# A change to a kernel

A Trainium2 kernel in Tile for eight cores. Each change is traced through the code before it is run; then its result is given, and at the end why.

## The inputs

From the reference program:

~~~python
kernel_name = 'mk_flamingo_gated_d1_seqx_r8_6d6b5d'
~~~

The reference program's inputs, by name, type and shape, before any split over the cores:

~~~text
x: bfloat16 [4, 256, 256]
ctx_1024: bfloat16 [4, 256, 128]
g_xattn: bfloat16 [1]
g_ffn: bfloat16 [1]
L0_xattn_Wq: bfloat16 [128, 128]
L0_xattn_bq: bfloat16 [128]
L0_xattn_Wk: bfloat16 [128, 128]
L0_xattn_bk: bfloat16 [128]
L0_ffn_rw1: bfloat16 [256, 128]
L0_ffn_rw2: bfloat16 [128, 8]
L0_ffn_w1: bfloat16 [8, 256, 1024]
L0_ffn_b1: bfloat16 [8, 1024]
L0_ffn_w2: bfloat16 [8, 1024, 256]
L0_ffn_b2: bfloat16 [8, 256]
~~~

## The kernel

This version passes the check below.

~~~python
from concourse import bass, mybir
from concourse.libnrt import (
    TRN2_NUM_CORES_PER_NODE,
    PhysicalAddress,
    get_dma_mask_from_physical,
    logical_to_physical_core_id,
)
from concourse.masks import make_identity
BF = mybir.dt.bfloat16
F32 = mybir.dt.float32
U32 = mybir.dt.uint32
FR = mybir.dt.float32r
ACTF = mybir.ActivationFunctionType
ALU = mybir.AluOpType
AX = mybir.AxisListType
ENG = mybir.EngineType
def input_shard_spec():
    ab = ("core_a", "core_b")
    return {
        "x": (ab, None, None),
        "ctx_1024": (ab, None, None),
        "L0_ffn_w1": ("hbm", None, None),
        "L0_ffn_b1": ("hbm", None),
        "L0_ffn_w2": ("hbm", None, None),
        "L0_ffn_b2": ("hbm", None),
    }
def kernel(tc, ins, outs):
    nc = tc.nc
    x, ctx, out = ins["x"], ins["ctx_1024"], outs[0]
    wq, wk, bq = ins["L0_xattn_Wq"], ins["L0_xattn_Wk"], ins["L0_xattn_bq"]
    rw1, rw2 = ins["L0_ffn_rw1"], ins["L0_ffn_rw2"]
    w1, b1, w2, b2 = ins["L0_ffn_w1"], ins["L0_ffn_b1"], ins["L0_ffn_w2"], ins["L0_ffn_b2"]
    NE, NCH, LAG = 4, 8, 3
    with (
        tc.sbuf_pool(name="const", bufs=1) as cp,
        tc.sbuf_pool(name="work", bufs=2) as wp,
        tc.psum_pool(name="ps", bufs=1) as pp,
        tc.manual_schedule(engines={ENG.PE, ENG.DVE, ENG.Activation, ENG.SP, ENG.Pool}),
    ):
        def ps(shape, dt, tag, bufs):
            return pp.tile(shape, dt, name=tag, tag=tag, bufs=bufs)
        def misc(shape, dt=F32):
            return ps(shape, dt, "m", 2)
        def half(shape=(128, 256), dt=F32):
            return ps(list(shape), dt, "s1", 3)
        def bank(shape, dt=F32):
            return ps(shape, dt, "y", 2)
        def load(q, shape, name, src):
            t = cp.tile(shape, BF, name=name)
            q.dma_start(out=t[:], in_=src)
            return t
        ctx_sb = load(nc.sync, [128, 2, 128], "ctx_sb", ctx[0].rearrange("(t p) c -> p t c", p=128))
        wq_sb = load(nc.scalar, [128, 128], "wq_sb", wq[:, :])
        wk_sb = load(nc.gpsimd, [128, 128], "wk_sb", wk[:, :])
        b1_sb = load(nc.gpsimd, [32, 128], "b1_sb", b1[:, :].rearrange("e (c p) -> (e c) p", p=128))
        nc.scalar.preload_act_table_set("gelu_and_others")
        x_sb = load(nc.sync, [128, 2, 256], "x_sb", x[0].rearrange("(t p) d -> p t d", p=128))
        bq_sb = load(nc.sync, [128, 1], "bq_sb", bq[:].rearrange("(p o) -> p o", o=1))
        par = nc.vector.partition_id() % 2
        w1_all = cp.tile([128, NE, 2, 1024], BF, name="w1_all")
        w1_sb = [w1_all[:, e] for e in range(NE)]
        w2_sb = [cp.tile([128, 8, 256], BF, name=f"w2_sb{e}") for e in range(NE)]
        def ld1(e, lo=0, hi=1024):
            nc.sync.dma_start(out=w1_sb[e][:, :, lo:hi], in_=w1[e, :, lo:hi].rearrange("(h p) i -> p h i", p=128))
        def ld2(e, lo=0, hi=8):
            nc.sync.dma_start(out=w2_sb[e][:, lo:hi], in_=w2[e, lo * 128:hi * 128].rearrange("(c p) d -> p c d", p=128))
        ld2(0, 0, 4)
        ld2(0, 4, 8)
        for e in range(1, NE):
            ld2(e)
        ld1(0, 0, 512)
        rw1_sb = load(nc.sync, [128, 2, 128], "rw1_sb", rw1[:, :].rearrange("(h p) r -> p h r", p=128))
        ld1(0, 512, 1024)
        ld1(1)
        nc.sync.dma_start(out=w1_all[:, 2:4].rearrange("p e h i -> p (e h) i"), in_=w1[2:4].rearrange("e (h p) i -> p (e h) i", p=128))
        zero = cp.tile([128, 256], BF, name="zero")
        nc.vector.memset(zero[:], 0.0)
        identf = cp.tile([128, 128], F32, name="identf")
        make_identity(nc, identf[:])
        gx_sb = load(nc.gpsimd, [128, 1], "gx_sb", ins["g_xattn"][:].partition_broadcast(128))
        nhalf = cp.tile([128, 2], F32, name="nhalf")
        nc.gpsimd.memset(nhalf[:], -0.5)
        eps = cp.tile([128, 1], F32, name="eps")
        nc.gpsimd.memset(eps[:], 1e-5)
        ones = cp.tile([128, 128], BF, name="ones")
        nc.gpsimd.memset(ones[:], 1.0)
        iota8 = cp.tile([128, 8], F32, name="iota8")
        nc.gpsimd.iota(iota8[:], pattern=[[1, 8]], base=0, channel_multiplier=0, allow_small_or_imprecise_dtypes=True)
        gf_sb = load(nc.gpsimd, [128, 1], "gf_sb", ins["g_ffn"][:].partition_broadcast(128))
        b2_sb = cp.tile([128, 128], BF, name="b2_sb")
        nc.gpsimd.memset(b2_sb[:], 0.0)
        nc.gpsimd.dma_start(out=b2_sb[0:8, :], in_=b2[:, :].rearrange("e (h p) -> (e h) p", p=128))
        rw2_sb = load(nc.gpsimd, [128, 8], "rw2_sb", rw2[:, :])
        ident = cp.tile([128, 128], BF, name="ident")
        nc.vector.tensor_copy(ident[:], identf[:])
        identr = cp.tile([128, 128], FR, name="identr")
        nc.vector.tensor_copy(identr[:], identf[:])
        nident2 = cp.tile([128, 2, 128], FR, name="nident2")
        nc.vector.tensor_scalar(nident2[:], identf[:].unsqueeze(1).to_broadcast([128, 2, 128]), -1.0, None, op0=ALU.mult)
        m6 = cp.tile([128, 2, 128], BF, name="m6")
        mask = cp.tile([128, 2, 8], BF, name="mask")
        cT = cp.tile([128, 2, 128], BF, name="cT")
        ct_bank = ps([128, 512], F32, "ct", 1)
        dm = ct_bank[:, 256:512]
        def warm(n, w=256):
            for _ in range(n):
                nc.tensor.matmul(dm[:, 0:w], lhsT=zero[:, 0:128], rhs=zero[:, 0:w], start=True, stop=True)
        warm(5)
        tr = misc([128, 256], BF)
        for t in range(2):
            nc.tensor.transpose(tr[:, t * 128:(t + 1) * 128], ctx_sb[:, t, :], ident[:])
        warm(1, 128)
        a_ps = misc([128, 256])
        nc.tensor.matmul(a_ps[:, 0:128], lhsT=wq_sb[:], rhs=wk_sb[:], start=True, stop=True)
        ctxT = cp.tile([128, 256], FR, name="ctxT")
        nc.vector.tensor_copy(ctxT[:], tr[:])
        a_sb = cp.tile([128, 128], FR, name="a_sb")
        nc.scalar.copy(a_sb[:], a_ps[:, 0:128])
        warm(1)
        bt_ps = half([128, 32], BF)
        nc.tensor.transpose(bt_ps[:], b1_sb[:], ident[0:32, 0:32])
        qb_ps = half([128, 1])
        nc.tensor.matmul(qb_ps[:], lhsT=wk_sb[:], rhs=bq_sb[:], start=True, stop=True)
        qb = cp.tile([128, 1], F32, name="qb")
        gb1 = cp.tile([128, 32], BF, name="gb1")
        nc.scalar.activation(gb1[:], bt_ps[:], ACTF.Gelu)
        b1T = cp.tile([128, 32], F32, name="b1T")
        nc.scalar.copy(b1T[:], bt_ps[:])
        tg = cp.tile([128, 2], F32, name="tg")
        nc.scalar.preload_act_table_set("natural_log_exp_and_others")
        nc.scalar.activation(tg[:, 0:1], gx_sb[:], ACTF.Exp, scale=2.0)
        q_ps = misc([128, 256])
        nc.tensor.matmul(q_ps[:], lhsT=a_sb[:], rhs=ctxT[:], start=True, stop=True)
        warm(3)
        mv1 = cp.tile([128, 2, 2], F32, name="mv1")
        st1 = cp.tile([128, 2, 6], F32, name="st1")
        nc.vector.bn_stats(st1[:, 0, :], x_sb[:, 0, :])
        nc.vector.tensor_copy(qb[:], qb_ps[:])
        nc.vector.bn_stats(st1[:, 1, :], x_sb[:, 1, :])
        qT = [cp.tile([128, 128], FR, name=f"qT{i}") for i in range(2)]
        for i in range(2):
            nc.vector.tensor_scalar(qT[i][:], q_ps[:, i * 128:(i + 1) * 128], qb[:], None, op0=ALU.add)
        en = []
        for i in range(2):
            e_ps = half()
            nc.tensor.matmul(e_ps[:], lhsT=qT[i][:], rhs=ctxT[:], start=True, stop=True)
            en.append(e_ps)
        cT_ps = ct_bank[:, 0:8].rearrange("p (h e) -> p h e", h=2)
        def cprime(e, hs=(0, 1), lo=0, hi=NCH):
            for h in hs:
                for c in range(lo, hi):
                    nc.tensor.matmul(cT_ps[:, h, e:e + 1], lhsT=w2_sb[e][:, c, h * 128:(h + 1) * 128], rhs=gb1[:, e * NCH + c:e * NCH + c + 1], start=c == 0, stop=c == NCH - 1)
        warm(4)
        rs1 = cp.tile([128, 2], F32, name="rs1")
        nms = cp.tile([128, 1], F32, name="nms")
        for t in range(2):
            nc.vector.bn_aggr(mv1[:, t, :], st1[:, t, :])
        nc.vector.tensor_scalar(rs1[:], mv1[:, :, 1], 1e-5, None, op0=ALU.add)
        negm = cp.tile([128, 2], F32, name="negm")
        for i in range(2):
            nc.vector.tensor_reduce(negm[:, i:i + 1], en[i][:], axis=AX.X, op=ALU.max, negate=True)
        nc.gpsimd.tensor_tensor(rs1[:], rs1[:], nhalf[:], op=ALU.pow)
        nc.gpsimd.tensor_scalar(nms[:], mv1[:, 0, 0:1], rs1[:, 0:1], -1.0, op0=ALU.mult, op1=ALU.mult)
        for tile in (m6, cT):
            nc.gpsimd.memset(tile[:], 0.0)
        every = [cp.tile([128, 8, w], BF, name=f"every{i}") for i, w in enumerate((256, 128, 128))]
        flags_all = cp.tile([128, 8, 8], F32, name="flags_all")
        rw1r = cp.tile([128, 2, 128], FR, name="rw1r")
        xs = [cp.tile([128, 256], FR, name=f"xs{t}") for t in range(2)]
        iotal = cp.tile([128, 4], F32, name="iotal")
        att = [cp.tile([128, 256], FR, name=f"att{i}") for i in range(2)]
        z = [cp.tile([128, 1], F32, name=f"z{i}") for i in range(2)]
        dz = [cp.tile([128, 128], FR, name=f"dz{i}") for i in range(2)]
        attT = cp.tile([128, 2, 256], FR, name="attT")
        xnT = [cp.tile([128, 2, 128], FR, name=f"xnT{t}") for t in range(2)]
        for i in range(2):
            nc.scalar.activation(att[i][:], en[i][:], ACTF.Exp, bias=negm[:, i:i + 1], accum_out=z[i][:])
        nc.scalar.activation(xs[0][:], x_sb[:, 0, :], ACTF.Identity, bias=nms[:], scale=rs1[:, 0:1])
        nc.vector.tensor_scalar(tg[:, 0:1], tg[:, 0:1], 1.0, None, op0=ALU.add)
        nc.vector.tensor_scalar(xs[1][:], x_sb[:, 1, :], mv1[:, 1, 0:1], rs1[:, 1:2], op0=ALU.subtract, op1=ALU.mult)
        nc.vector.reciprocal(z[0][:], z[0][:])
        nc.vector.reciprocal(tg[:, 0:1], tg[:, 0:1])
        nc.vector.tensor_scalar(dz[0][:], identr[:], z[0][:], None, op0=ALU.mult)
        nc.vector.reciprocal(z[1][:], z[1][:])
        nc.vector.tensor_scalar(tg[:, 0:1], tg[:, 0:1], -2.0, 1.0, op0=ALU.mult, op1=ALU.add)
        nc.vector.tensor_scalar(dz[1][:], identr[:], z[1][:], None, op0=ALU.mult)
        x2_ps = [bank([128, 256]) for _ in range(2)]
        for t in range(2):
            nc.tensor.matmul(x2_ps[t][:], lhsT=ident[:], rhs=x_sb[:, t, :], start=True, stop=False)
        cprime(0, (0,))
        warm(2)
        at_ps, xt_ps = [], []
        def att_transpose(i):
            q = half([128, 2, 128])
            p = [q[:, 0], half([128, 128])[:] if i else q[:, 1]]
            for j in range(2):
                nc.tensor.matmul(p[j], lhsT=att[i][:, j * 128:(j + 1) * 128], rhs=dz[i][:], start=True, stop=True)
            at_ps.append([q, p])
        def x_transpose(t):
            p = misc([128, 2, 128], FR)
            for j in range(2):
                nc.tensor.transpose(p[:, j, :], xs[t][:, j * 128:(j + 1) * 128], identr[:])
            xt_ps[t] = p
        xt_ps = {}
        x_transpose(1)
        cprime(0, (1,))
        att_transpose(0)
        att_transpose(1)
        x_transpose(0)
        cprime(1)
        nc.vector.tensor_scalar(xnT[1][:], xt_ps[1][:], tg[:, 0:1], None, op0=ALU.mult)
        nc.scalar.copy(attT[:, :, 0:128], at_ps[0][0][:])
        nc.vector.tensor_copy(attT[:, 0, 128:256], at_ps[1][1][0])
        nc.scalar.copy(attT[:, 1, 128:256], at_ps[1][1][1])
        nc.scalar.activation(xnT[0][:], xt_ps[0][:], ACTF.Copy, scale=tg[:, 0:1])
        t_ps = {1: misc([128, 2, 128])}
        def x2_rows(t):
            for j in range(2):
                nc.tensor.matmul(x2_ps[t][:], lhsT=xnT[t][:, j, :], rhs=attT[:, j, :], start=False, stop=j == 1)
        def x2_cols(h):
            for j in range(2):
                nc.tensor.matmul(t_ps[1][:, h, :], lhsT=attT[:, j, h * 128:(h + 1) * 128], rhs=xnT[1][:, j, :], start=False, stop=False)
        x2_rows(1)
        for h in range(2):
            nc.tensor.matmul(t_ps[1][:, h, :], lhsT=x_sb[:, 1, h * 128:(h + 1) * 128], rhs=ident[:], start=h == 0, stop=False)
        x2_rows(0)
        for h in range(2):
            x2_cols(h)
        warm(1)
        b2T = ct_bank[:, 8:16].rearrange("p (e h) -> p h e", h=2)
        cprime(2, (0,))
        nc.vector.tensor_copy(iotal[:], iota8[:, bass.ds(par * 4, 4)])
        acc = [cp.tile([128, 256], F32, name=f"acc{t}") for t in range(2)]
        x2c = cp.tile([128, 256], FR, name="x2c")
        mean1 = cp.tile([128, 128], FR, name="mean1")
        rsr = [cp.tile([128, 1], FR, name=f"rsr{t}") for t in range(2)]
        xn2T = cp.tile([128, 2, 256], BF, name="xn2T")
        xn2Ts = [xn2T[:, :, t * 128:(t + 1) * 128] for t in range(2)]
        xn2Tr = cp.tile([128, 2, 256], FR, name="xn2Tr")
        mv, rsb = {}, {}
        def stats(t):
            st = wp.tile([128, 6], F32, name="st", tag="st")
            nc.vector.bn_stats(st[:], x2_ps[t][:])
            return st
        def variance(t, st):
            m = wp.tile([128, 2], F32, name="mv", tag="mv")
            nc.vector.bn_aggr(m[:], st[:])
            nc.scalar.activation(rsr[t][:], m[:, 1:2], ACTF.Ln, bias=eps[:])
            return m
        m = variance(1, stats(1))
        st = stats(0)
        nc.vector.tensor_copy(mean1[:], m[:, 0:1].to_broadcast([128, 128]))
        m = variance(0, st)
        nc.vector.tensor_scalar(x2c[:], x2_ps[0][:], m[:, 0:1], None, op0=ALU.subtract)
        def spread(t):
            p = half([128, 128])
            nc.tensor.matmul(p[:], lhsT=rsr[t][:].to_broadcast([128, 128]), rhs=identr[:], start=True, stop=True)
            rsb[t] = cp.tile([128, 128], F32, name=f"rsb{t}")
            nc.scalar.activation(rsb[t][:], p[:], ACTF.Exp, scale=-0.5)
        def scaled(dst, t):
            nc.vector.tensor_tensor(dst[:, :, t * 128:(t + 1) * 128], t_ps[t][:], rsb[t][:].unsqueeze(1).to_broadcast([128, 2, 128]), op=ALU.mult)
        spread(1)
        nc.tensor.matmul(t_ps[1][:], lhsT=mean1[:], rhs=nident2[:], start=False, stop=True)
        cprime(2, (1,), 0, 4)
        spread(0)
        cprime(2, (1,), 4)
        cprime(3, (0,), 0, 4)
        t_ps[0] = misc([128, 2, 128], FR)
        for h in range(2):
            nc.tensor.transpose(t_ps[0][:, h, :], x2c[:, h * 128:(h + 1) * 128], identr[:])
        cprime(3, (0,), 4)
        cprime(3, (1,), 0, 4)
        nc.scalar.preload_act_table_set("gelu_and_others")
        nc.gpsimd.tensor_copy(rw1r[:], rw1_sb[:])
        nc.gpsimd.memset(flags_all[:], 0.0)
        for ev in every:
            nc.gpsimd.memset(ev[:, 1:8, :], 0.0)
        for t in (1, 0):
            for dst in (xn2T, xn2Tr):
                scaled(dst, t)
        hT = {}
        def gelu(e, c, s):
            t = wp.tile([128, 256], BF, name="hT", tag="hT", bufs=32)
            nc.scalar.activation(t[:], s[:], ACTF.Gelu, bias=b1T[:, e * NCH + c:e * NCH + c + 1])
            hT[e, c] = t
        def up(e, c):
            s = dm if c % 4 == 3 else misc([128, 256]) if (e, c) == (0, 4) else half()
            for h in range(2):
                nc.tensor.matmul(s[:], lhsT=w1_sb[e][:, h, c * 128:(c + 1) * 128], rhs=xn2T[:, h, :], start=h == 0, stop=h == 1)
            gelu(e, c, s)
        def up_first():
            cprime(3, (1,), 4)
            ss = [*(half() for _ in range(3)), dm]
            for t in (1, 0):
                if not t:
                    nc.tensor.matmul(ct_bank[:, 8:16], lhsT=b2_sb[:], rhs=ident[:, 0:8], start=True, stop=True)
                for c in range(4):
                    for h in range(2):
                        nc.tensor.matmul(ss[c][:, t * 128:(t + 1) * 128], lhsT=w1_sb[0][:, h, c * 128:(c + 1) * 128], rhs=xn2Ts[t][:, h, :], start=h == 0, stop=h == 1)
            router1()
            for t in range(2):
                nc.vector.tensor_scalar(acc[t][:], x2_ps[t][:], 0.5, None, op0=ALU.mult)
            nc.vector.tensor_copy(cT[:, :, 4:8], cT_ps)
            nc.vector.tensor_tensor(cT[:, :, 0:4], cT[:, :, 4:8], b2T, op=ALU.add)
            for c in range(4):
                gelu(0, c, ss[c])
        def c_rows():
            c_ps = misc([128, 256], BF)
            for h in range(2):
                nc.tensor.transpose(c_ps[:, h * 128:(h + 1) * 128], cT[:, h, :], ident[:])
            nc.vector.tensor_copy(c_sb[:], c_ps[:])
        ys = {}
        c_sb = cp.tile([128, 256], BF, name="c_sb")
        def down(e, c, t, first):
            nc.tensor.matmul(ys[e, t], lhsT=hT[e, c][:, t * 128:(t + 1) * 128], rhs=w2_sb[e][:, c, :], start=first, stop=c == NCH - 1)
        R = {}
        def router1():
            r_ps = misc([128, 256])
            for h in range(2):
                nc.tensor.matmul(r_ps[:], lhsT=rw1r[:, h, :], rhs=xn2Tr[:, h, :], start=h == 0, stop=h == 1)
            R["r"] = r_ps
        def router1b():
            hr = cp.tile([128, 256], F32, name="hr")
            r_ps = R["r"]
            nc.scalar.activation(hr[:], r_ps[:], ACTF.Gelu)
            hi = cp.tile([128, 256], BF, name="hi")
            lo = cp.tile([128, 256], BF, name="lo")
            nc.vector.tensor_copy(hi[:], hr[:])
            nc.vector.tensor_tensor(lo[:], hr[:], hi[:], op=ALU.subtract)
            R["hr"] = hi, lo
        cw = cp.tile([128, 2, 4], F32, name="cw")
        def gate():
            nc.scalar.activation(tg[:, 1:2], gf_sb[:], ACTF.Tanh)
        def router2():
            hr = R["hr"]
            l_ps = misc([128, 2, 8])
            for t in range(2):
                for i, part in enumerate(hr):
                    nc.tensor.matmul(l_ps[:, t, :], lhsT=part[:, t * 128:(t + 1) * 128], rhs=rw2_sb[:], start=i == 0, stop=i == 1)
            m8 = cp.tile([128, 2, 8], F32, name="m8")
            ix = cp.tile([128, 2, 8], U32, name="ix")
            for t in range(2):
                nc.vector.max(m8[:, t, :], l_ps[:, t, :])
            zs = cp.tile([128, 2, 8], F32, name="zs")
            nc.vector.tensor_tensor(zs[:], m8[:], m8[:, :, 0:1].to_broadcast([128, 2, 8]), op=ALU.subtract)
            nc.scalar.activation(zs[:], zs[:], ACTF.Tanh, scale=0.5)
            for t in range(2):
                nc.vector.max_index(ix[:, t, :], m8[:, t, :], l_ps[:, t, :])
            R["zs"], R["ix"] = zs, ix
        def router3():
            zs, ix = R["zs"], R["ix"]
            ixf = cp.tile([128, 2, 2], F32, name="ixf")
            nc.vector.tensor_copy(ixf[:], ix[:, :, 0:2])
            mk = mask[:].rearrange("p t (k e) -> p t k e", k=2)
            den = cp.tile([128, 2, 8], F32, name="den")
            nc.vector.tensor_scalar(den[:], zs[:], -1.0, 1.0, op0=ALU.mult, op1=ALU.add)
            nc.vector.tensor_tensor(mk, iotal[:].unsqueeze(1).unsqueeze(1).to_broadcast([128, 2, 2, 4]), ixf[:].unsqueeze(3).to_broadcast([128, 2, 2, 4]), op=ALU.is_equal)
            nc.vector.reciprocal(den[:], den[:])
            ex = cp.tile([128, 2, 8], F32, name="ex")
            nc.vector.scalar_tensor_tensor(ex[:], zs[:], 1.0, den[:], op0=ALU.add, op1=ALU.mult)
            zz = cp.tile([128, 2, 1], F32, name="zz")
            nc.vector.tensor_reduce(zz[:], ex[:], axis=AX.X, op=ALU.add)
            mw = cp.tile([128, 2, 2, 4], F32, name="mw")
            nc.vector.tensor_tensor(mw[:], mk, ex[:, :, 0:2].unsqueeze(3).to_broadcast([128, 2, 2, 4]), op=ALU.mult)
            nc.vector.reciprocal(zz[:], zz[:])
            nc.vector.tensor_tensor(cw[:], mw[:, :, 0, :], mw[:, :, 1, :], op=ALU.add)
            nc.vector.scalar_tensor_tensor(cw[:], cw[:], tg[:, 1:2], zz[:].to_broadcast([128, 2, 4]), op0=ALU.mult, op1=ALU.mult)
            w01 = cp.tile([128, 2, 2], F32, name="w01")
            R["w"] = w01, ex, zz
        cnt = cp.tile([128, 8], F32, name="cnt")
        def counts():
            n_ps = misc([128, 8])
            for t in range(2):
                nc.tensor.matmul(n_ps[:], lhsT=ones[:], rhs=mask[:, t, :], start=t == 0, stop=t == 1)
            nc.vector.tensor_copy(cnt[:], n_ps[:])
            nc.vector.tensor_scalar(m6[:, :, 4:8], cw[:], -1.0, None, op0=ALU.mult)
            w01, ex, zz = R["w"]
            nc.vector.scalar_tensor_tensor(w01[:], ex[:, :, 0:2], tg[:, 1:2], zz[:].to_broadcast([128, 2, 2]), op0=ALU.mult, op1=ALU.mult)
        m6T = cp.tile([128, 256], BF, name="m6T")
        def fold1():
            fl = cp.tile([128, 8], F32, name="fl")
            nc.vector.tensor_reduce(fl[:], flags_all[:, bass.ds(par, 4, step=2), :].rearrange("p r f -> p f r"), axis=AX.X, op=ALU.add)
            nc.vector.tensor_scalar(fl[:], fl[:], 0.0, None, op0=ALU.is_gt)
            g = cp.tile([128, 2, 2, 4], F32, name="g")
            f4 = fl[:].rearrange("p (k e) -> p k e", k=2).unsqueeze(1).to_broadcast([128, 2, 2, 4])
            nc.vector.tensor_tensor(g[:], f4, R["w"][0][:].unsqueeze(3).to_broadcast([128, 2, 2, 4]), op=ALU.mult)
            nc.vector.tensor_tensor(m6[:, :, 0:4], g[:, :, 0, :], g[:, :, 1, :], op=ALU.add)
        def fold2():
            wt_ps = misc([128, 256], BF)
            for t in range(2):
                nc.tensor.transpose(wt_ps[:, t * 128:(t + 1) * 128], m6[:, t, :], ident[:])
            nc.vector.tensor_copy(m6T[:], wt_ps[:])
        def fold3():
            for t in range(2):
                co = misc([128, 256])
                nc.tensor.matmul(co[:], lhsT=m6T[:, t * 128:(t + 1) * 128], rhs=c_sb[:], start=True, stop=True)
                nc.vector.tensor_tensor(acc[t][:], co[:], acc[t][:], op=ALU.add)
        parts = [ev[:, 0, :] for ev in every]
        def gather(dst, y, e, t, sl):
            nc.vector.scalar_tensor_tensor(dst, y, cw[:, t, e:e + 1], acc[t][:, sl], op0=ALU.mult, op1=ALU.add)
        groups = [(0, 0), (0, 1), (1, 0), (2, 0), (3, 0), (1, 1), (2, 1), (3, 1)]
        order, done = [], 0
        for g in range(NE * NCH):
            order.append(("up", g))
            while done < 64 and g != 3:
                e, c = groups[done // NCH][0], done % NCH
                if e * NCH + c > g - LAG or done >= 1.15 * (g - LAG + 1):
                    break
                order.append(("down", done))
                done += 1
        order += [("down", d) for d in range(done, 64)]
        def steps(todo):
            for kind, g in todo:
                if kind == "up":
                    if g == 0:
                        up_first()
                    elif g > 3:
                        up(g // NCH, g % NCH)
                    if g in hooks:
                        hooks[g]()
                else:
                    (e, t), c = groups[g // NCH], g % NCH
                    if c == 0:
                        ys[e, t] = bank([128, 256])[:]
                    down(e, c, t, c == 0)
                    if c == NCH - 1:
                        gather(parts[0] if e == NE - 1 else acc[t][:], ys[e, t], e, t, slice(0, 256))
        o = out[:, :, :].rearrange("b (t p) d -> t p b d", p=128)
        res = [cp.tile([128, 4, 256], BF, name=f"res{t}") for t in range(2)]
        def finish(i):
            t, lo = ((0, 0), (1, 0), (1, 128))[i]
            w = (256, 128, 128)[i]
            nc.vector.tensor_tensor(res[t][:, :, lo:lo + w], every[i][:, 0::2, :], every[i][:, 1::2, :], op=ALU.add)
            if i != 1:
                nc.sync.dma_start(out=o[t], in_=res[t][:])
        def last():
            for h in range(2):
                sl = slice(h * 128, (h + 1) * 128)
                for e, t in groups[-3:]:
                    y = half([128, 128])
                    for c in range(NCH):
                        nc.tensor.matmul(y[:], lhsT=hT[e, c][:, t * 128:(t + 1) * 128], rhs=w2_sb[e][:, c, sl], start=c == 0, stop=c == NCH - 1)
                    gather(parts[1 + h] if e == NE - 1 else acc[t][:, sl], y[:], e, t, sl)
        hooks = {4: router1b, 7: gate, 9: router2, 10: router3, 12: c_rows, 13: counts}
        split = order.index(("up", 14))
        steps(order[:split])
        with tc.collective(
            replica_groups=[list(range(8))],
            shared_outs=[*(ev[:, 1:8, :] for ev in every), flags_all[:]],
            sems=4,
        ) as cc:
            inc = cc.remote_dma_broadcast_einops(flags_all[:], cnt[:], remote_sem=cc.sems[3], repeat="R p f -> S p R f")
            cc.wait_inc(cc.sems[3], inc, acquire=[flags_all[:]])
            hooks = {22: fold1, 25: fold2, 28: fold3}
            node_cores = 4 * TRN2_NUM_CORES_PER_NODE
            def send(chunks):
                for arm in tc.SwitchCoreId([ENG.Pool], n=node_cores):
                    node = arm.node_id_4
                    rank = arm.logical % 8
                    first = arm.logical - rank
                    root = logical_to_physical_core_id(first, node)
                    pa = PhysicalAddress.from_phys(root, node_id=node)
                    if rank:
                        mask = get_dma_mask_from_physical(arm.pa.phys, root)
                        for i in chunks:
                            cc.remote_dma(
                                every[i][:, rank, :],
                                parts[i],
                                remote_sem=cc.sems[i],
                                pid=pa.pnc,
                                routing_id=pa.rid,
                                dma_engine_mask=mask,
                            )
                    else:
                        if chunks[0] == 0:
                            cc.wait_entry_barrier(synchronizes=[ev[:, 1:8, :] for ev in every])
                        total = sum(
                            get_dma_mask_from_physical(logical_to_physical_core_id(first + r, node), root).bit_count()
                            for r in range(1, 8)
                        )
                        for i in chunks:
                            cc.wait_inc(cc.sems[i], total, acquire=[every[i][:, 1:8, :]])
            cut = order.index(("down", 40))
            steps(order[split:cut])
            send((0,))
            steps(order[cut:-3 * NCH])
            last()
            finish(0)
            send((1, 2))
            finish(1)
            finish(2)
~~~

## The check

Each version is built for the chip and then run in the instruction-level simulator with its race detector on. The run must end, and the outputs must be finite and agree with the reference within bounds. A version can fail by a data race, a semaphore race, a deadlock, NaN or inf, wrong values, a read of memory that it has not written, or a refusal by the build. The simulator fills memory that was never written with NaN and refuses most reads of bytes that still belong to an earlier tile. Tile gives a tile its slot at its first write; tiles of one tag take their slots in the order in which the code first writes them, while other ready work may be reordered; a deadlock over slots is found when the kernel is built.

## Change 1, to the kernel above

~~~diff
--- before.py
+++ after.py
@@ -441,7 +441,7 @@
                     for c in range(NCH):
                         nc.tensor.matmul(y[:], lhsT=hT[e, c][:, t * 128:(t + 1) * 128], rhs=w2_sb[e][:, c, sl], start=c == 0, stop=c == NCH - 1)
                     gather(parts[1 + h] if e == NE - 1 else acc[t][:, sl], y[:], e, t, sl)
-        hooks = {4: router1b, 7: gate, 9: router2, 10: router3, 12: c_rows, 13: counts}
+        hooks = {6: router1b, 8: gate, 10: router2, 11: router3, 12: c_rows, 13: counts}
         split = order.index(("up", 14))
         steps(order[:split])
         with tc.collective(
~~~

### Trace

1. The diff has one hunk, the `hooks` dictionary used by the first `steps(order[:split])`. `router1b` moves from up 4 to up 6, `gate` from 7 to 8, `router2` from 9 to 10 and `router3` from 10 to 11; `c_rows` and `counts` stay at 12 and 13. Touched: PSUM tag "m" (2 slots), tiles `hr`, `hi`, `lo`, `tg[:, 1:2]`, `zs`, `ix`, `mask`, `cw`, and where all of these stand in the PE, ACT and DVE orders. No shape, index or semaphore alters.

2. Do the "m" slots still come free? First writes run `t_ps[1]`, `t_ps[0]`, `r_ps` (in `router1`), the up (0,4) tile, `l_ps`, `c_ps`, `n_ps`. `r_ps` follows `t_ps[1]` and up (0,4) follows `t_ps[0]`, both read by `scaled` earlier. `l_ps` needs the up (0,4) tile released by gelu(0,4), and through its operands `hi` and `lo` it needs the Gelu of `router1b`. That Gelu now follows gelu(0,6) on ACT, and `l_ps` is first written after up 10. `c_ps` needs `r_ps` released by the Gelu of `router1b`, which is already issued. No cycle arises.

3. Does the later router Gelu block "s1" or `dm`? Up 5 and up 6 reuse the half slots freed by gelu(0,0) and gelu(0,1); up 7 uses `dm`, freed by gelu(0,3). None of these waits on the router Gelu. ACT then runs gelu 6, router Gelu, gelu 7, gelu 8, Tanh. This place is clean.

4. Do the helpers find their Python entries? `R["r"]` is set inside `up_first`, `R["hr"]` at hook 6 before hook 10, `R["zs"], R["ix"]` at hook 10 before hook 11, and `R["w"]` at hook 11 before `counts` at 13. `tg[:, 1:2]` is written at hook 8 and read in `router3` at 11. All are defined in time.

5. Who reads `cw`? `gather` does: `scalar_tensor_tensor(dst, y, cw[:, t, e:e + 1], acc[t][:, sl], ...)`, called when `c == NCH - 1`. The first call is at down 7, group (0,0). Its position comes from the loop that builds `order`, with break test `e * NCH + c > g - LAG or done >= 1.15 * (g - LAG + 1)`.
   - g=0 to 2: 0 > g-3, no down. g=3 is skipped by `g != 3`.
   - g=4: limits are c ≤ 1 and done < 2.3, so downs 0 and 1.
   - g=5: down 2. g=6: down 3. g=7: down 4. g=8: down 5. g=9: down 6.
   - g=10: for done=7, 7 > 7 is false and 7 >= 9.2 is false, so down 7 is appended. Downs 8 and 9 follow (c = 0 and 1; 8 and 9 are under 9.2), and 10 >= 9.2 stops it.
   - g=11 comes only after these.

6. In `steps`, `if g in hooks: hooks[g]()` runs straight after its up. The sequence is therefore up 10, `router2`, down 7, `gather` for (0,0), downs 8 and 9, up 11, `router3`. Before the change hook 10 was `router3`, placed just ahead of that gather.

7. Does anything write `cw` earlier? `cw = cp.tile([128, 2, 4], F32, name="cw")` has no memset. Its first write is `nc.vector.tensor_tensor(cw[:], mw[:, :, 0, :], mw[:, :, 1, :], op=ALU.add)` in `router3`, followed by the in-place scaling. Both are now after the gather that reads `cw[:, 0, 0:1]`. DVE is in the manual schedule, so its order is the written order, and dependencies follow that same order: the gather has no earlier writer to wait on. The write of `router3` becomes a write after a read, not a source for it. The question stays open and leads to a failure.

8. What does the read meet? Tile gives a tile its slot at its first write, so at the gather `cw` has neither slot nor contents. If the build lets it through, the bytes were never written as `cw`, and any NaN in them would go into `acc[0]`. The fault is the same on every schedule.

9. Remaining gathers: group (0,1) ends at down 15. At g=13, done=12 passes 12 < 12.65, and later downs come later still, so down 15 is past up 11 and reads a finished `cw`. `counts` at 13 and `fold1` at 22 also read finished data. The cores' sends and semaphore counts are untouched.

10. Weighing: slots, table order and Python names hold. One fault is certain: the gather of (0,0) is issued between up 10 and up 11 and reads `cw` before any instruction writes it. It comes before any wrong value could reach an output. The forecast is a read of unwritten memory, with NaN or a build-time slot complaint as less likely ways for it to show.

Verdict before the run: it reads memory that it has not written, or goes out of bounds (chance of passing: 2 in 100).

### Result

The version read memory that it had not written, or went out of bounds.

~~~text
concourse.bass_interp.WorkerFailure: Worker process crashed during simulation: 1 (exit code 1), 2 (exit code 1), 3 (exit code 1), 4 (exit code 1), 5 (exit code 1), 6 (exit code 1), 7 (exit code 1), 8 (exit code 1)
Worker 1 raised RuntimeError: Attempt to read data for sbuf tensor cw_400 (id: 79) accessed memory that's uninitialized
(The other workers' errors are in this exception's `raised`, and on stderr.)
~~~

## Trying a fix

Steps 5 to 7 found it: `cw_400` (id 79), reported by worker 1, is `cw`, read by the (0,0) gather at down 7 ahead of `router3`. Down 7 must follow up 11; `LAG` 4 supplies that and keeps all four moved hooks.

~~~diff
--- before.py
+++ after.py
@@ -31,5 +31,5 @@
     rw1, rw2 = ins["L0_ffn_rw1"], ins["L0_ffn_rw2"]
     w1, b1, w2, b2 = ins["L0_ffn_w1"], ins["L0_ffn_b1"], ins["L0_ffn_w2"], ins["L0_ffn_b2"]
-    NE, NCH, LAG = 4, 8, 3
+    NE, NCH, LAG = 4, 8, 4
     with (
         tc.sbuf_pool(name="const", bufs=1) as cp,
~~~

At g=10, down 7 meets 7 > 6 and stops; at g=11 it is appended behind up 11 and its hook `router3`, so `cw` is written first. Downs only move later, each `hT` exists, and `down 40` stays in the tail, since g=31 ends with done=33. Slot counts are unchanged. The remaining risk is a hidden second fault from the later router hooks, which seems small. Chance of passing: 93 in 100.

The patched version passed the check.

The run confirms that the patched version builds, runs to the end and agrees with the reference; it was not run on a chip. The patch cures the fault, since `router3` now writes `cw` before down 7 reads it, and all four moved hooks stay. It gives up a little early interleaving, because `LAG` sets the place of the downs throughout `order`. The `hooks` dictionary is another place to mend: key 10 now holds `router2`, which must run before `router3`, so `router3` could return to 10 with `router2` back at 9. That variant was not run.

## Why change 1 failed

The deciding rule comes from the code: a hook runs directly after its up, and the downs appended for that up come after the hook. A read that is placed ahead of every write of its tile has no producer to wait for. In the original kernel `10: router3` ran in the hook of up 10, just ahead of down 7, and that alone protected the read.

A chip would be harmed: leftover SBUF bytes would scale the expert output added into `acc[0]`, and nothing later corrects that.

The trace in hindsight. The cause is the right one, reached in steps 5 to 7. Down 15 follows up 16, well after `router3`, so only the (0, 0) gather precedes the write. The absence of a cycle in step 2 and the reuse in step 3 also hold, and the patched version ran with the moved hooks in place.

Step 8 left open "If the build lets it through", and step 10 kept NaN or a slot complaint as alternatives. The result settles both: the build gave a program, and the simulator refused the read of the sbuf tensor before any NaN was reported.

To carry over. When hooks are moved along an interleaved schedule, compute from the schedule's own break tests where the first consumer falls, and check that the hook that first writes its operand (here `cw`) still runs before it. One place later was enough to lose the only producer.
